# A change to a kernel

A Trainium2 kernel in Tile for eight cores. Each change is traced through the code before it is run; then its result is given, and at the end why.

## The inputs

From the reference program:

~~~python
kernel_name = 'mk_xattn_ffn_d1_seqx_r8_7d802f'
~~~

The reference program's inputs, by name, type and shape, before any split over the cores:

~~~text
x: bfloat16 [8, 56, 128]
ctx_768: bfloat16 [8, 1500, 96]
L0_xattn_Wq: bfloat16 [128, 512]
L0_xattn_Wk: bfloat16 [96, 512]
L0_xattn_Wv: bfloat16 [96, 512]
L0_xattn_Wout: bfloat16 [512, 128]
L0_xattn_bout: bfloat16 [128]
L0_ffn_clip_x: bfloat16 [1]
L0_ffn_clip_down: bfloat16 [1]
L0_ffn_w_gate: bfloat16 [352, 128]
L0_ffn_w_up: bfloat16 [352, 128]
L0_ffn_w_down: bfloat16 [128, 352]
~~~

## The kernel

This version passes the check below.

~~~python
import struct
from concourse import bass, mybir
from concourse.libnrt import PhysicalAddress, get_dma_mask_from_physical, logical_to_physical_core_id
F32 = mybir.dt.float32
BF = mybir.dt.bfloat16
FH = mybir.dt.float16
I32 = mybir.dt.int32
ALU = mybir.AluOpType
ACT = mybir.ActivationFunctionType
AX = mybir.AxisListType
ENG = mybir.EngineType
PSUM = bass.MemoryType.PSUM
N = 56
D = 128
CD = 96
H = 8
KP = 125
NJ = 12
EPS = 1e-5
HALF = 1536.0
HK = 700
TINY = 1e-18
ONES2 = struct.unpack("f", struct.pack("I", 0x3F803F80))[0]
SHIFT = 24.0
ZLO = 1.0
ZHI = 60000.0
CORES = 8
def input_shard_spec():
    batch = (("core_a", "core_b", "hbm"), None, None)
    return {"x": batch, "ctx_768": batch}
def kernel(tc, ins, outs):
    nc = tc.nc
    sb_cm = tc.tile_pool(name="sb", bufs=1)
    wk_cm = tc.tile_pool(name="wk", bufs=2)
    sim_cm = tc.tile_pool(name="ps_sim", bufs=4, space=PSUM)
    acc_cm = tc.tile_pool(name="ps_acc", bufs=2, space=PSUM)
    tp_cm = tc.tile_pool(name="ps_tp", bufs=2, space=PSUM)
    with sb_cm as sb, wk_cm as wk, sim_cm as ps_sim, acc_cm as ps_acc, tp_cm as ps_tp:
        kernel(nc, tc, ins, outs[0], sb, wk, ps_sim, ps_acc, ps_tp)
def kernel(nc, tc, ins, out, sb, wk, ps_sim, ps_acc, ps_tp):
    pe, act, dve, pool = nc.tensor, nc.scalar, nc.vector, nc.gpsimd
    def T(shape, dt, name):
        return sb.tile(shape, dt, name=name, tag=name)
    def PT(shape, dt, name):
        return ps_tp.tile(shape, dt, name=name, tag="tp")
    def PS(shape, dt, name):
        return ps_sim.tile(shape, dt, name=name, tag="sp")
    def PA(shape, dt, name):
        return ps_acc.tile(shape, dt, name=name, tag="acc")
    M1 = T([128, CORES, 1], F32, "M1")
    M2 = T([128, CORES, 1], F32, "M2")
    oall = T([N // 2, 7, 2, D], BF, "oall")
    warm = T([128, 128], BF, "warm")
    dve.memset(warm[:].bitcast(F32), 0.0)
    dve.memset(oall[:, 0:3].rearrange("n b t d -> n (b t d)").bitcast(F32), 0.0)
    identf = T([128, 128], F32, "identf")
    pool.memset(identf[:], 1.0)
    pool.affine_select(out=identf[:], in_=identf[:], pattern=[[-1, 128]], compare_op=ALU.is_equal,
                       fill=0.0, base=0, channel_multiplier=1)
    x_sb = T([N, D], BF, "x_sb")
    xp = T([N, D], BF, "xp")
    wq = T([D, 512], BF, "wq")
    wkk = T([CD, 512], BF, "wkk")
    ctx = T([KP, NJ, CD], BF, "ctx")
    wv = T([CD, 512], BF, "wv")
    wo = T([128, 4, D], BF, "wo")
    w2 = T([128, 6, D], BF, "w2")
    wd = T([D, 352], BF, "wd")
    bb = T([N, D], BF, "bb")
    clips = T([128, 2], BF, "clips")
    with tc.collective(replica_groups=[list(range(CORES))], shared_outs=[M1[:], M2[:], oall[:]], sems=3) as cc, \
            tc.manual_schedule(engines={ENG.PE, ENG.Activation, ENG.DVE, ENG.Pool, ENG.SP}):
        nc.sync.dma_start(out=x_sb[:], in_=ins["x"][0])
        ctx_src = ins["ctx_768"][0].rearrange("(p j) d -> p j d", j=NJ)
        act.dma_start(out=wkk[:], in_=ins["L0_xattn_Wk"][:, :])
        nc.sync.dma_start(out=wq[:], in_=ins["L0_xattn_Wq"][:, :])
        nc.sync.dma_start(out=ctx[:, 0:4, :], in_=ctx_src[:, 0:4, :])
        nc.sync.dma_start(out=ctx[:, 4:12, :], in_=ctx_src[:, 4:12, :])
        nc.sync.dma_start(out=wv[:], in_=ins["L0_xattn_Wv"][:, :])
        nc.sync.dma_start(out=wo[:], in_=ins["L0_xattn_Wout"].rearrange("(c p) d -> p c d", p=128))
        for t in range(2):
            nc.sync.dma_start(out=xp[28 * t:28 * t + 28, :], in_=ins["x"][0].rearrange("(e t) d -> t e d", t=2)[t])
        for k, nm in enumerate(("L0_ffn_w_gate", "L0_ffn_w_up")):
            src = ins[nm]
            nc.sync.dma_start(out=w2[:, 3 * k:3 * k + 2, :], in_=src[0:256, :].rearrange("(c p) d -> p c d", p=128))
            nc.sync.dma_start(out=w2[:, 3 * k + 2, :], in_=src[224:352, :])
        nc.sync.dma_start(out=wd[:], in_=ins["L0_ffn_w_down"][:, :])
        act.preload_act_table_set("natural_log_exp_and_others")
        epsc = T([N, 1], F32, "epsc")
        dve.memset(epsc[:], EPS)
        epsd = T([N, 1], F32, "epsd")
        dve.memset(epsd[:], EPS * D * D)
        ident = T([128, 128], BF, "ident")
        dve.tensor_copy(ident[:], identf[:])
        identh = T([128, 128], FH, "identh")
        dve.tensor_copy(identh[:], identf[:])
        ctxT = T([CD + 1, NJ * KP], BF, "ctxT")
        dve.memset(ctxT[CD:CD + 1, 0:HK].bitcast(F32), ONES2)
        qk = T([CD + 1, 8, N], FH, "qk")
        ones112 = T([112, 1], FH, "ones112")
        ctx1 = T([KP, NJ, 98], BF, "ctx1")
        pool.memset(qk[CD:CD + 1, :, :].rearrange("p h n -> p (h n)"), -SHIFT)
        pool.memset(ctx1[:, :, CD:98], 1.0)
        pool.dma_start(out=clips[:, 0:1], in_=ins["L0_ffn_clip_x"][:].partition_broadcast(128))
        pool.dma_start(out=clips[:, 1:2], in_=ins["L0_ffn_clip_down"][:].partition_broadcast(128))
        pool.dma_start(out=bb[:], in_=ins["L0_xattn_bout"][:].partition_broadcast(N))
        pool.memset(ones112[:], 1.0)
        def heat(n, pool_of=PT):
            wps = pool_of([128, 128], F32, "wps")
            for k in range(n):
                pe.matmul(wps[:], lhsT=warm[:], rhs=warm[:], start=True, stop=True)
        heat(23, PA)
        st = T([N, 6], F32, "st")
        dve.bn_stats(out=st[:], in_=x_sb[:])
        mv = T([N, 2], F32, "mv")
        dve.bn_aggr(out=mv[:], in_=st[:])
        dve.memset(ctxT[CD:CD + 1, HK:].bitcast(F32), ONES2)
        lv = T([N, 1], F32, "lv")
        act.activation(out=lv[:], in_=mv[:, 1:2], func=ACT.Ln, bias=epsc[:])
        rs = T([N, 1], F32, "rs")
        act.activation(out=rs[:], in_=lv[:], func=ACT.Exp, scale=-0.5)
        xn = T([N, D], FH, "xn")
        dve.tensor_scalar(out=xn[:], in0=x_sb[:], scalar1=mv[:, 0:1], scalar2=rs[:], op0=ALU.subtract, op1=ALU.mult)
        pwk = PT([128, 4, CD], BF, "pwk")
        for c in range(4):
            pe.transpose(pwk[:, c, :], wkk[:, 128 * c:128 * c + 128], ident[0:CD, 0:CD])
        wkT = T([128, 4, CD], BF, "wkT")
        act.copy(wkT[:], pwk[:])
        heat(4, PA)
        def ctx_group(g, pool_of):
            pc = pool_of([CD, 4, 128], BF, "pc%d" % g)
            for k in range(4):
                pe.transpose(pc[:, k, 0:KP], ctx[:, 4 * g + k, :], ident[0:KP, 0:KP])
            return pc
        def ctx_out(copy, g, pc):
            copy(ctxT[0:CD, 500 * g:500 * g + 500].rearrange("p (j n) -> p j n", j=4), pc[:, :, 0:KP])
        pxn = PT([D, N], FH, "pxn")
        pe.transpose(pxn[:], xn[:], identh[0:N, 0:N])
        xnT = T([D, N], FH, "xnT")
        dve.tensor_copy(xnT[:].rearrange("d (t e) -> d t e", t=2), pxn[:].rearrange("d (e t) -> d t e", t=2))
        dve.memset(oall[:, 3:7].rearrange("n b t d -> n (b t d)").bitcast(F32), 0.0)
        pc0 = ctx_group(0, PS)
        pool.tensor_copy(ctx1[:, 0:4, 0:CD], ctx[:, 0:4, :])
        pool.tensor_copy(ctx1[:, 4:12, 0:CD], ctx[:, 4:12, :])
        qT = T([128, 4, N], FH, "qT")
        pq = [PT([128, 2, N], F32, "pq%d" % k) for k in range(2)]
        for c in range(4):
            pe.matmul(pq[c // 2][:, c % 2, :], lhsT=wq[:, 128 * c:128 * c + 128], rhs=xnT[:], start=True, stop=True)
        for s in range(2):
            rows = slice(64 * s, 64 * s + 64)
            dve.tensor_copy(qT[rows, 0:2], pq[0][rows])
            act.copy(qT[rows, 2:4], pq[1][rows])
        pc1 = ctx_group(1, PS)
        ctx_out(act.copy, 0, pc0)
        def fold_k(s, pool_of):
            pqk = pool_of([CD, 4, N], F32, "pqk")
            for c in range(4):
                pe.matmul(pqk[:, c, :], lhsT=wkT[64 * s:64 * s + 64, c, :], rhs=qT[64 * s:64 * s + 64, c, :],
                          start=True, stop=True)
            dve.tensor_copy(qk[0:CD, 4 * s:4 * s + 4, :], pqk[:])
        fold_k(0, PA)
        pwv = PT([128, 4, CD], BF, "pwv")
        for c in range(4):
            pe.transpose(pwv[:, c, :], wv[:, 128 * c:128 * c + 128], ident[0:CD, 0:CD])
        wvT = T([128, 4, CD], BF, "wvT")
        pc2 = ctx_group(2, PT)
        ctx_out(act.copy, 1, pc1)
        ctx_out(dve.tensor_copy, 2, pc2)
        dve.tensor_copy(wvT[:], pwv[:])
        def sims(hf, i):
            sp = PS([KP, 448], F32, "sp")
            for k in range(2):
                j = 2 * i + k
                pe.matmul(sp[:, 224 * k:224 * k + 224], lhsT=ctxT[:, KP * j:KP * j + KP],
                          rhs=qk[:, 4 * hf:4 * hf + 4, :].rearrange("p c n -> p (c n)"), start=True, stop=True)
            pr = wk.tile([KP, 448], FH, name="pr", tag="pr", bufs=8)
            act.activation(out=pr[:], in_=sp[:], func=ACT.Exp, scale=0.125)
            return pr
        def pv(acc, pr, i):
            for k in range(2):
                j = 2 * i + k
                for c in range(2):
                    lo = 224 * k + 112 * c
                    pe.matmul(acc[:, c, :], lhsT=pr[:, lo:lo + 112], rhs=ctx1[:, j, 0:97],
                              start=(j == 0 and c == 0), stop=(j == NJ - 1), skip_group_check=True)
        on = [[T([112, CD], FH, "on%d%d" % (k, c)) for c in range(2)] for k in range(2)]
        ot = [[T([CD, 112], FH, "ot%d%d" % (k, c)) for c in range(2)] for k in range(2)]
        rz = T([112, 4], F32, "rz")
        zc = T([112, 4], F32, "zc")
        bad = T([112, 4], FH, "bad")
        def scale_rows(acc, hf):
            sl = slice(2 * hf, 2 * hf + 2)
            dve.reciprocal(rz[:, sl], acc[:, :, CD])
            dve.tensor_scalar(out=zc[:, sl], in0=acc[:, :, CD], scalar1=ZHI, scalar2=None, op0=ALU.min)
            for c in range(2):
                h = 2 * hf + c
                if c == 1:
                    check_rows(acc, hf)
                dve.tensor_tensor(out=on[hf][c][:], in0=acc[:, c, 0:CD], in1=rz[:, h:h + 1].to_broadcast([112, CD]), op=ALU.mult)
        def check_rows(acc, hf):
            sl = slice(2 * hf, 2 * hf + 2)
            dve.scalar_tensor_tensor(out=bad[:, sl], in0=zc[:, sl], scalar=ZLO, in1=acc[:, :, CD],
                                     op0=ALU.max, op1=ALU.not_equal)
        def flip(hf, c, copy):
            pot = PT([CD, 112], FH, "pot%d" % c)
            pe.transpose(pot[:], on[hf][c][:], identh[0:112, 0:112])
            copy(ot[hf][c][:], pot[:])
        wvo = [T([CD, 4, D], FH, "wvo%d" % k) for k in range(2)]
        def fold_o(s):
            pw = (PA if s == 0 else PT)([CD, 4, D], F32, "pw%d" % s)
            for c in range(4):
                pe.matmul(pw[:, c, :], lhsT=wvT[64 * s:64 * s + 64, c, :], rhs=wo[64 * s:64 * s + 64, c, :],
                          start=True, stop=True)
            dve.tensor_copy(wvo[s][:], pw[:])
        def project(py, hf, c):
            for s in range(2):
                pe.matmul(py[:], lhsT=ot[hf][c][:, N * s:N * s + N], rhs=wvo[hf][:, 2 * c + s, :],
                          start=(hf + c + s == 0), stop=(hf + c + s == 3))
        xb = T([N, D], F32, "xb")
        x1 = T([N, D], F32, "x1")
        xs = T([N, 1], F32, "xs")
        xcf = T([N, D + 2], F32, "xc")
        pool.memset(xcf[:, D:D + 2], TINY)
        xc = xcf[:, 0:D]
        sq = T([N, D], F32, "sq")
        ss = T([N, 1], F32, "ss")
        lv2 = T([N, 1], F32, "lv2")
        rs2 = T([N, 1], F32, "rs2")
        sd2 = T([N, 1], F32, "sd2")
        rmr = T([N, 1], F32, "rmr")
        rm0 = T([N, 1], F32, "rm0")
        rm1 = T([N, 1], F32, "rm1")
        def residual_ln(py):
            dve.scalar_tensor_tensor(out=x1[:], in0=py[:], scalar=1.0, in1=xb[:], op0=ALU.mult, op1=ALU.add,
                                     accum_out=xs[:])
            act.activation(out=sq[:], in_=x1[:], func=ACT.Square, bias=xs[:], scale=-float(D), accum_out=ss[:])
            dve.tensor_scalar(out=xc, in0=x1[:], scalar1=float(D), scalar2=xs[:], op0=ALU.mult, op1=ALU.subtract)
            act.activation(out=lv2[:], in_=ss[:], func=ACT.Ln, bias=epsd[:], scale=1.0 / D)
            dve.tensor_reduce(out=rm0[:], in_=xcf[:], axis=AX.X, op=ALU.max, apply_absolute_value=True)
            dve.reciprocal(rmr[:], rm0[:])
            act.activation(out=sd2[:], in_=lv2[:], func=ACT.Exp, scale=0.5)
            act.activation(out=rs2[:], in_=lv2[:], func=ACT.Exp, scale=-0.5)
        amax = T([128, 6], F32, "amax")
        wsc = T([128, 6], F32, "wsc")
        winv = T([128, 6], F32, "winv")
        w2q = T([128, 6, D], FH, "w2q")
        w2d = T([128, 6, D], FH, "w2d")
        w2T = [T([D, 3, 128], FH, "w2T%d" % k) for k in range(2)]
        chalf = T([128, N], FH, "chalf")
        pool.memset(chalf[:], -HALF)
        def gu_max():
            dve.tensor_reduce(out=amax[:], in_=w2[:], axis=AX.X, op=ALU.max, apply_absolute_value=True)
        def gu_scale():
            dve.tensor_scalar(out=wsc[:], in0=amax[:], scalar1=1.0 / 127.0, scalar2=None, op0=ALU.mult)
            dve.reciprocal(winv[:], wsc[:])
        def gu_quant(c):
            pool.tensor_scalar(out=w2q[:, c, :], in0=w2[:, c, :], scalar1=winv[:, c:c + 1], scalar2=HALF,
                              op0=ALU.mult, op1=ALU.add)
        def gu_dequant(c):
            pool.tensor_scalar(out=w2d[:, c, :], in0=w2q[:, c, :], scalar1=-HALF, scalar2=wsc[:, c:c + 1],
                              op0=ALU.add, op1=ALU.mult)
        dmax = T([D, 1], F32, "dmax")
        dsc = T([D, 1], F32, "dsc")
        dinv = T([D, 1], F32, "dinv")
        dt_ = T([D, 352], FH, "dt_")
        wdq = T([D, 352], FH, "wdq")
        wdT = T([128, 3, D], FH, "wdT")
        ce = T([128, 2], F32, "ce")
        ce1 = T([128, 2], F32, "ce1")
        sg = T([128, 2], F32, "sg")
        idsc = T([128, 2, 128], F32, "idsc")
        def d_max():
            dve.tensor_reduce(out=dmax[:], in_=wd[:], axis=AX.X, op=ALU.max, apply_absolute_value=True)
        def d_scale():
            dve.tensor_scalar(out=dsc[:], in0=dmax[:], scalar1=1.0 / 127.0, scalar2=None, op0=ALU.mult)
            dve.reciprocal(dinv[:], dsc[:])
        def d_quant():
            pool.tensor_scalar(out=dt_[:], in0=wd[:], scalar1=dinv[:], scalar2=HALF, op0=ALU.mult, op1=ALU.add)
            pool.tensor_scalar(out=wdq[:], in0=dt_[:], scalar1=-HALF, scalar2=dsc[:], op0=ALU.add, op1=ALU.mult)
        act.activation(out=ce[:], in_=clips[:], func=ACT.Exp, scale=-1.0)
        pool.tensor_tensor(out=xb[:], in0=xp[:], in1=bb[:], op=ALU.add)
        pool.tensor_scalar(out=ce1[:], in0=ce[:], scalar1=1.0, scalar2=127.0, op0=ALU.add, op1=ALU.mult)
        acc0 = PA([112, 2, CD + 1], F32, "acc0")
        pr = [None] * 12
        def S(i):
            pr[i] = sims(i // 6, i % 6)
        def PV(i):
            pv(acc0 if i < 6 else acc1, pr[i], i % 6)
        for i in range(4):
            S(i)
        fold_k(1, PT)
        fold_o(0)
        fold_o(1)
        gu_max()
        gu_scale()
        dve.reciprocal(sg[:], ce1[:])
        d_max()
        d_scale()
        for c in range(6):
            gu_quant(c)
        for c in range(6):
            gu_dequant(c)
        for i in range(6):
            S(i + 4)
            PV(i)
        scale_rows(acc0, 0)
        acc1 = PA([112, 2, CD + 1], F32, "acc1")
        S(10)
        PV(6)
        S(11)
        PV(7)
        PV(8)
        PV(9)
        PV(10)
        PV(11)
        scale_rows(acc1, 1)
        flip(0, 0, act.copy)
        flip(0, 1, act.copy)
        py = PA([N, D], F32, "py")
        project(py, 0, 0)
        flip(1, 0, dve.tensor_copy)
        pbad = PS([1, 4], F32, "pbad")
        pe.matmul(pbad[:], lhsT=ones112[:], rhs=bad[:], start=True, stop=True)
        flag = T([1, 1], I32, "flag")
        dve.tensor_reduce(out=flag[:], in_=pbad[:], axis=AX.X, op=ALU.max)
        flip(1, 1, dve.tensor_copy)
        project(py, 0, 1)
        project(py, 1, 0)
        project(py, 1, 1)
        for k in range(2):
            pool.tensor_scalar(out=idsc[:, k, :], in0=identf[:], scalar1=(ce1, sg)[k][:, k:k + 1], scalar2=1.0,
                              op0=ALU.mult, op1=ALU.mult)
            if k == 0:
                d_quant()
        unsafe = nc.values_load(flag[0:1, 0:1], engines=[ENG.PE, ENG.Activation, ENG.DVE])
        heat(17)
        residual_ln(py)
        with tc.If(unsafe > 0, preferred_fallthrough_block=False):
            mx2 = T([112, 4, 3], F32, "mx2")
            mx = T([112, 4], F32, "mx")
            mrow = T([112, 4, CD + 1], FH, "mrow")
            dve.memset(mrow[:], 0.0)
            for c in range(4):
                for k in range(3):
                    ma = PS([112, 500], F32, "ma")
                    pe.matmul(ma[:], lhsT=qk[0:CD, 2 * c:2 * c + 2, :].rearrange("p h n -> p (h n)"),
                              rhs=ctxT[0:CD, 500 * k:500 * k + 500], start=True, stop=True)
                    dve.tensor_reduce(out=mx2[:, c, k:k + 1], in_=ma[:], axis=AX.X, op=ALU.max)
            dve.tensor_reduce(out=mx[:], in_=mx2[:], axis=AX.X, op=ALU.max)
            dve.tensor_scalar(out=mrow[:, :, CD], in0=mx[:], scalar1=-1.0, scalar2=None, op0=ALU.mult)
            pmr = PT([CD + 1, 4, 112], FH, "pmr")
            for c in range(4):
                pe.transpose(pmr[:, c, :], mrow[:, c, :], identh[0:112, 0:112])
            dve.tensor_copy(qk[CD:CD + 1, :, :].rearrange("p h n -> p (h n)"),
                            pmr[CD:CD + 1, :, :].rearrange("p c n -> p (c n)"))
            for hf in range(2):
                accb = PA([112, 2, CD + 1], F32, "accb%d" % hf)
                for i in range(6):
                    pv(accb, sims(hf, i), i)
                scale_rows(accb, hf)
                for c in range(2):
                    flip(hf, c, dve.tensor_copy)
            pyb = PA([N, D], F32, "pyb")
            for k in range(4):
                project(pyb, k // 2, k % 2)
            residual_ln(pyb)
        dve.tensor_tensor(out=rm1[:], in0=rmr[:], in1=sd2[:], op=ALU.mult)
        heat(1)
        def broadcast(rm, P, op, name, M, k):
            prm = PT([128, P], F32, name + "p")
            pe.matmul(prm[:], lhsT=rm[:].to_broadcast([P, 128]), rhs=idsc[0:P, k, 0:P], start=True, stop=True)
            mine = T([128, 1], F32, name)
            dve.tensor_reduce(out=mine[:], in_=prm[:], axis=AX.X, op=op)
            return cc.remote_dma_broadcast_einops(M[:], mine[:], remote_sem=cc.sems[k], repeat="R p c -> S p R c")
        def chip(name, M, k, inc, op):
            cc.wait_inc(cc.sems[k], inc, acquire=[M[:]])
            r = T([128, 1], F32, name + "r")
            dve.tensor_reduce(out=r[:], in_=M[:], axis=AX.XY, op=op)
            return r
        def inverse(r, name):
            t = T([128, 1], F32, name)
            dve.reciprocal(t[:], r[:])
            return t
        def quant(dst, src, inv, shape, name):
            t = T(shape, F32, name + "t")
            dve.tensor_scalar(out=t[:], in0=src, scalar1=inv[:], scalar2=127.0, op0=ALU.mult, op1=ALU.min)
            dve.tensor_scalar(out=dst, in0=t[:], scalar1=-128.0, scalar2=HALF, op0=ALU.max, op1=ALU.add)
        x2 = T([N, D], F32, "x2")
        dve.tensor_scalar(out=x2[:], in0=xc, scalar1=rs2[:], scalar2=None, op0=ALU.mult)
        inc1 = broadcast(rm1, N, ALU.min, "m1", M1, 0)
        px2 = PT([D, N], F32, "px2")
        pe.transpose(px2[:], x2[:], identf[0:N, 0:N])
        act.preload_act_table_set("silu_and_others")
        x2T = T([D, N], F32, "x2T")
        act.copy(x2T[:], px2[:])
        for k, copy in enumerate((dve.tensor_copy, act.copy)):
            pw2 = PS([D, 3, 128], FH, "pw2%d" % k)
            for c in range(3):
                pe.transpose(pw2[:, c, :], w2d[:, 3 * k + c, :], identh[:])
            copy(w2T[k][:], pw2[:])
        pwd = PT([128, 3, D], FH, "pwd")
        for c, lo in enumerate((0, 128, 224)):
            pe.transpose(pwd[:, c, :], wdq[:, lo:lo + 128], identh[:])
        act.copy(wdT[:], pwd[:])
        pool.memset(wdT[0:32, 2, :], 0.0)
        heat(6, PS)
        pgu = [PS([128, 3, N], F32, "pg"), PS([128, 3, N], F32, "pu")]
        for k in range(2):
            for c in range(3):
                pe.matmul(pgu[k][:, c, :], lhsT=w2T[k][:, c, :], rhs=chalf[:], start=(c == 0), stop=False,
                          skip_group_check=True)
        heat(6, PS)
        inv1 = chip("a", M1, 0, inc1, ALU.min)
        xq = T([D, N], FH, "xq")
        quant(xq[:], x2T[:], inv1, [D, N], "qa")
        sx = inverse(inv1, "sx")
        for k in range(2):
            for c in range(3):
                pe.matmul(pgu[k][:, c, :], lhsT=w2T[k][:, c, :], rhs=xq[:], start=False, stop=(c == 2),
                          skip_group_check=True)
        sl = T([128, 3, N], F32, "sl")
        hh = T([128, 3, N], F32, "hh")
        act.activation(out=sl[:], in_=pgu[0][:], func=ACT.Silu, scale=sx[:])
        dve.tensor_tensor(out=hh[:], in0=pgu[1][:], in1=sl[:], op=ALU.mult)
        po = PT([N, D], F32, "po")
        for c in range(3):
            pe.matmul(po[:], lhsT=chalf[:], rhs=wdT[:, c, :], start=(c == 0), stop=False, skip_group_check=True)
        heat(12, PA)
        rmh = T([128, 1], F32, "rmh")
        dve.tensor_reduce(out=rmh[:], in_=hh[:], axis=AX.XY, op=ALU.max, apply_absolute_value=True)
        inc2 = broadcast(rmh, 128, ALU.max, "m2", M2, 1)
        heat(14, PA)
        sh = chip("b", M2, 1, inc2, ALU.max)
        inv2 = inverse(sh, "inv2")
        hq = T([128, 3, N], FH, "hq")
        hc = T([128, 3, N], F32, "hc")
        dve.tensor_scalar(out=hc[:], in0=hh[:], scalar1=inv2[:], scalar2=127.0, op0=ALU.mult, op1=ALU.min)
        for c in range(3):
            dve.tensor_scalar(out=hq[:, c, :], in0=hc[:, c, :], scalar1=-128.0, scalar2=HALF, op0=ALU.max, op1=ALU.add)
            pe.matmul(po[:], lhsT=hq[:, c, :], rhs=wdT[:, c, :], start=False, stop=(c == 2), skip_group_check=True)
        shx = T([128, 1], F32, "shx")
        dve.tensor_tensor(out=shx[:], in0=sh[:], in1=sx[:], op=ALU.mult)
        fin = T([N, D], BF, "fin")
        dve.scalar_tensor_tensor(out=fin[:], in0=po[:], scalar=shx[0:N, :], in1=x1[:], op0=ALU.mult, op1=ALU.add)
        for arm in tc.SwitchCoreId([ENG.Pool], n=512):
            rank = arm.logical % CORES
            base = arm.logical - rank
            def phys(r):
                return logical_to_physical_core_id((base + r) % 128, arm.node_id_4 & 1, trn_type="TRN2")
            root = phys(0)
            if rank == 0:
                total = sum(bin(get_dma_mask_from_physical(phys(r), root)).count("1") for r in range(1, CORES)) * 2
                cc.wait_inc(cc.sems[2], total, acquire=[oall[:]])
            else:
                for t in range(2):
                    cc.remote_dma(oall[:, rank - 1, t, :], fin[28 * t:28 * t + 28, :], remote_sem=cc.sems[2],
                                  pid=PhysicalAddress.from_phys(root).pnc, routing_id=arm.pa.rid,
                                  dma_engine_mask=get_dma_mask_from_physical(arm.pa.phys, root))
    for t, eng in enumerate((nc.sync, nc.scalar)):
        eng.dma_start(out=out[0].rearrange("(e t) d -> t e d", t=2)[t], in_=fin[28 * t:28 * t + 28, :])
    nc.sync.dma_start(out=out[1:8].rearrange("b (n t) d -> n b t d", t=2), in_=oall[:])
~~~

## The check

Each version is built for the chip and then run in the instruction-level simulator with its race detector on. The run must end, and the outputs must be finite and agree with the reference within bounds. A version can fail by a data race, a semaphore race, a deadlock, NaN or inf, wrong values, a read of memory that it has not written, or a refusal by the build. The simulator fills memory that was never written with NaN and refuses most reads of bytes that still belong to an earlier tile. Tile gives a tile its slot at its first write; tiles of one tag take their slots in the order in which the code first writes them, while other ready work may be reordered; a deadlock over slots is found when the kernel is built.

## Change 1, to the kernel above

~~~diff
--- before.py
+++ after.py
@@ -20,6 +20,7 @@
 HALF = 1536.0
 HK = 700
 TINY = 1e-18
+CH = 112
 ONES2 = struct.unpack("f", struct.pack("I", 0x3F803F80))[0]
 SHIFT = 24.0
 ZLO = 1.0
@@ -52,7 +53,7 @@
     oall = T([N // 2, 7, 2, D], BF, "oall")
     warm = T([128, 128], BF, "warm")
     dve.memset(warm[:].bitcast(F32), 0.0)
-    dve.memset(oall[:, 0:3].rearrange("n b t d -> n (b t d)").bitcast(F32), 0.0)
+    dve.memset(oall[:].rearrange("n b t d -> n (b t d)").bitcast(F32), 0.0)
     identf = T([128, 128], F32, "identf")
     pool.memset(identf[:], 1.0)
     pool.affine_select(out=identf[:], in_=identf[:], pattern=[[-1, 128]], compare_op=ALU.is_equal,
@@ -81,10 +82,11 @@
         for t in range(2):
             nc.sync.dma_start(out=xp[28 * t:28 * t + 28, :], in_=ins["x"][0].rearrange("(e t) d -> t e d", t=2)[t])
         for k, nm in enumerate(("L0_ffn_w_gate", "L0_ffn_w_up")):
-            src = ins[nm]
-            nc.sync.dma_start(out=w2[:, 3 * k:3 * k + 2, :], in_=src[0:256, :].rearrange("(c p) d -> p c d", p=128))
-            nc.sync.dma_start(out=w2[:, 3 * k + 2, :], in_=src[224:352, :])
-        nc.sync.dma_start(out=wd[:], in_=ins["L0_ffn_w_down"][:, :])
+            src = ins[nm][:, :]
+            nc.sync.dma_start(out=w2[:, 3 * k:3 * k + 3, :],
+                              in_=bass.AP(src.tensor, src.offset, [[D, 128], [CH * D, 3], [1, D]]))
+        for lo in (0, 176):
+            nc.sync.dma_start(out=wd[:, lo:lo + 176], in_=ins["L0_ffn_w_down"][:, lo:lo + 176])
         act.preload_act_table_set("natural_log_exp_and_others")
         epsc = T([N, 1], F32, "epsc")
         dve.memset(epsc[:], EPS)
@@ -114,13 +116,15 @@
         dve.bn_stats(out=st[:], in_=x_sb[:])
         mv = T([N, 2], F32, "mv")
         dve.bn_aggr(out=mv[:], in_=st[:])
-        dve.memset(ctxT[CD:CD + 1, HK:].bitcast(F32), ONES2)
         lv = T([N, 1], F32, "lv")
         act.activation(out=lv[:], in_=mv[:, 1:2], func=ACT.Ln, bias=epsc[:])
         rs = T([N, 1], F32, "rs")
         act.activation(out=rs[:], in_=lv[:], func=ACT.Exp, scale=-0.5)
         xn = T([N, D], FH, "xn")
-        dve.tensor_scalar(out=xn[:], in0=x_sb[:], scalar1=mv[:, 0:1], scalar2=rs[:], op0=ALU.subtract, op1=ALU.mult)
+        dve.tensor_scalar(out=xn[:], in0=x_sb[:], scalar1=mv[:, 0:1], scalar2=None, op0=ALU.subtract)
+        dve.memset(ctxT[CD:CD + 1, HK:].bitcast(F32), ONES2)
+        rsd = T([N, N], FH, "rsd")
+        dve.tensor_scalar(out=rsd[:], in0=identh[0:N, 0:N], scalar1=rs[:], scalar2=None, op0=ALU.mult)
         pwk = PT([128, 4, CD], BF, "pwk")
         for c in range(4):
             pe.transpose(pwk[:, c, :], wkk[:, 128 * c:128 * c + 128], ident[0:CD, 0:CD])
@@ -129,36 +133,43 @@
         heat(4, PA)
         def ctx_group(g, pool_of):
             pc = pool_of([CD, 4, 128], BF, "pc%d" % g)
-            for k in range(4):
+            ctx_flip(g, pc, range(4))
+            return pc
+        def ctx_flip(g, pc, ks):
+            for k in ks:
                 pe.transpose(pc[:, k, 0:KP], ctx[:, 4 * g + k, :], ident[0:KP, 0:KP])
-            return pc
         def ctx_out(copy, g, pc):
             copy(ctxT[0:CD, 500 * g:500 * g + 500].rearrange("p (j n) -> p j n", j=4), pc[:, :, 0:KP])
-        pxn = PT([D, N], FH, "pxn")
-        pe.transpose(pxn[:], xn[:], identh[0:N, 0:N])
+        pxn = PT([D, N], F32, "pxn")
+        pe.matmul(pxn[:], lhsT=xn[:], rhs=rsd[:], start=True, stop=True)
         xnT = T([D, N], FH, "xnT")
         dve.tensor_copy(xnT[:].rearrange("d (t e) -> d t e", t=2), pxn[:].rearrange("d (e t) -> d t e", t=2))
-        dve.memset(oall[:, 3:7].rearrange("n b t d -> n (b t d)").bitcast(F32), 0.0)
-        pc0 = ctx_group(0, PS)
+        pc0, pc1 = [PS([CD, 4, 128], BF, "pc%d" % g) for g in range(2)]
+        ctx_flip(0, pc0, (0, 1))
         pool.tensor_copy(ctx1[:, 0:4, 0:CD], ctx[:, 0:4, :])
         pool.tensor_copy(ctx1[:, 4:12, 0:CD], ctx[:, 4:12, :])
         qT = T([128, 4, N], FH, "qT")
         pq = [PT([128, 2, N], F32, "pq%d" % k) for k in range(2)]
         for c in range(4):
             pe.matmul(pq[c // 2][:, c % 2, :], lhsT=wq[:, 128 * c:128 * c + 128], rhs=xnT[:], start=True, stop=True)
-        for s in range(2):
+        ctx_flip(0, pc0, (2, 3))
+        def keep_q(s):
             rows = slice(64 * s, 64 * s + 64)
             dve.tensor_copy(qT[rows, 0:2], pq[0][rows])
             act.copy(qT[rows, 2:4], pq[1][rows])
-        pc1 = ctx_group(1, PS)
+        def fold_k(s, pqk):
+            for c in range(4):
+                pe.matmul(pqk[c], lhsT=wkT[64 * s:64 * s + 64, c, :], rhs=qT[64 * s:64 * s + 64, c, :],
+                          start=True, stop=True)
+        keep_q(0)
         ctx_out(act.copy, 0, pc0)
-        def fold_k(s, pool_of):
-            pqk = pool_of([CD, 4, N], F32, "pqk")
-            for c in range(4):
-                pe.matmul(pqk[:, c, :], lhsT=wkT[64 * s:64 * s + 64, c, :], rhs=qT[64 * s:64 * s + 64, c, :],
-                          start=True, stop=True)
-            dve.tensor_copy(qk[0:CD, 4 * s:4 * s + 4, :], pqk[:])
-        fold_k(0, PA)
+        ctx_flip(1, pc1, (0, 1))
+        pk = [PA([CD, 2, N], F32, "pk%d" % k) for k in range(2)]
+        fold_k(0, [pk[c // 2][:, c % 2, :] for c in range(4)])
+        dve.tensor_copy(qk[0:CD, 0:2, :], pk[0][:])
+        act.copy(qk[0:CD, 2:4, :], pk[1][:])
+        keep_q(1)
+        ctx_flip(1, pc1, (2, 3))
         pwv = PT([128, 4, CD], BF, "pwv")
         for c in range(4):
             pe.transpose(pwv[:, c, :], wv[:, 128 * c:128 * c + 128], ident[0:CD, 0:CD])
@@ -277,9 +288,7 @@
         def d_quant():
             pool.tensor_scalar(out=dt_[:], in0=wd[:], scalar1=dinv[:], scalar2=HALF, op0=ALU.mult, op1=ALU.add)
             pool.tensor_scalar(out=wdq[:], in0=dt_[:], scalar1=-HALF, scalar2=dsc[:], op0=ALU.add, op1=ALU.mult)
-        act.activation(out=ce[:], in_=clips[:], func=ACT.Exp, scale=-1.0)
         pool.tensor_tensor(out=xb[:], in0=xp[:], in1=bb[:], op=ALU.add)
-        pool.tensor_scalar(out=ce1[:], in0=ce[:], scalar1=1.0, scalar2=127.0, op0=ALU.add, op1=ALU.mult)
         acc0 = PA([112, 2, CD + 1], F32, "acc0")
         pr = [None] * 12
         def S(i):
@@ -288,18 +297,17 @@
             pv(acc0 if i < 6 else acc1, pr[i], i % 6)
         for i in range(4):
             S(i)
-        fold_k(1, PT)
+        pk1 = PT([CD, 4, N], F32, "pk")
+        fold_k(1, [pk1[:, c, :] for c in range(4)])
+        dve.tensor_copy(qk[0:CD, 4:8, :], pk1[:])
         fold_o(0)
         fold_o(1)
         gu_max()
         gu_scale()
-        dve.reciprocal(sg[:], ce1[:])
         d_max()
         d_scale()
         for c in range(6):
             gu_quant(c)
-        for c in range(6):
-            gu_dequant(c)
         for i in range(6):
             S(i + 4)
             PV(i)
@@ -314,6 +322,10 @@
         PV(10)
         PV(11)
         scale_rows(acc1, 1)
+        act.activation(out=ce[:], in_=clips[:], func=ACT.Exp, scale=-1.0)
+        pool.tensor_scalar(out=ce1[:], in0=ce[:], scalar1=1.0, scalar2=127.0, op0=ALU.add, op1=ALU.mult)
+        for c in range(6):
+            gu_dequant(c)
         flip(0, 0, act.copy)
         flip(0, 1, act.copy)
         py = PA([N, D], F32, "py")
@@ -332,6 +344,7 @@
                               op0=ALU.mult, op1=ALU.mult)
             if k == 0:
                 d_quant()
+        dve.reciprocal(sg[:], ce1[:])
         unsafe = nc.values_load(flag[0:1, 0:1], engines=[ENG.PE, ENG.Activation, ENG.DVE])
         heat(17)
         residual_ln(py)
@@ -399,10 +412,10 @@
                 pe.transpose(pw2[:, c, :], w2d[:, 3 * k + c, :], identh[:])
             copy(w2T[k][:], pw2[:])
         pwd = PT([128, 3, D], FH, "pwd")
-        for c, lo in enumerate((0, 128, 224)):
+        for c, lo in enumerate((0, CH, 2 * CH)):
             pe.transpose(pwd[:, c, :], wdq[:, lo:lo + 128], identh[:])
         act.copy(wdT[:], pwd[:])
-        pool.memset(wdT[0:32, 2, :], 0.0)
+        pool.memset(wdT[0:128 - CH, 1:3, :], 0.0)
         heat(6, PS)
         pgu = [PS([128, 3, N], F32, "pg"), PS([128, 3, N], F32, "pu")]
         for k in range(2):
~~~

### Trace

1. The hunks in order.
   - `CH = 112` is a new constant.
   - The zeroing of `oall` becomes one early DVE memset; the later memset of blocks 3:7 goes.
   - `w2` loads through a hand-built DRAM access pattern; `wd` loads in two column halves.
   - `xn` loses its factor `rs`; a new `rsd` [56, 56] FH takes it; the memset of `ctxT[CD:CD + 1, HK:]` moves a few lines down.
   - `ctx_flip` splits the transposes; `pxn` becomes an F32 matmul result; `pc0`, `pc1` are allocated together (tag "sp").
   - `keep_q` and `fold_k` are split; `pk0`, `pk1` use tag "acc".
   - `ce` and `ce1` leave their early place.
   - The second fold uses a "tp" tile `pk`; `dve.reciprocal(sg[:], ce1[:])` and the `gu_dequant` loop leave their place.
   - `ce`, `ce1` and `gu_dequant` return after `scale_rows(acc1, 1)`.
   - `dve.reciprocal(sg[:], ce1[:])` returns just before `unsafe = nc.values_load(...)`.
   - The `wdT` chunks start at 0, 112, 224; the zeroed part becomes `wdT[0:16, 1:3, :]`.

2. `oall`. The memset covers 7*2*128 = 1792 bf16, 896 fp32 words, an even view. It sits before the collective block opens, ahead of every remote write and of the final read. All 28 partitions are covered. Closed.

3. `w2`. The pattern `[[D, 128], [CH * D, 3], [1, D]]` reads row 112c + p. First element p=0,c=0 is row 0; middle p=5,c=1 is row 117; last p=127,c=2 is row 351, the final row of 352. The destination `w2[:, 3 * k:3 * k + 3, :]` has shape 128 x 3 x 128, equal counts. The stepping of rows is on the DRAM side, so the partition rule for SBUF operands is not touched. In bounds.

4. `wd`. Halves 0:176 and 176:352 cover all 352 columns once, and `d_max` reads the whole tile afterwards. Closed by the two bounds.

5. Do the overlapped chunks still sum to the right product? Chunk 0 holds hidden rows 0..127, chunk 1 rows 112..239, chunk 2 rows 224..351. Duplicates are 112..127 (chunk 1, p 0..15) and 224..239 (chunk 2, p 0..15). `wdT[0:128 - CH, 1:3, :]` zeroes exactly those 16 partitions in chunks 1 and 2. The copy `act.copy(wdT[:], pwd[:])` precedes the memset in code, so a tracked write-after-write orders them. The row maximum over `hh` sees duplicates only, which changes no maximum. Consistent.

6. LayerNorm by matmul. `lhsT=xn[:]` is [56, 128] and `rhs=rsd[:]` is [56, 56]; the result xn.T @ diag(rs) is [128, 56] in F32, 224 bytes per partition, within one bank. Both operands are FH. `identh` is written in full earlier by DVE, and `rs` by ScalarE before `rsd`. The row scale lands on column n of the transposed tile, as wanted. The extra fp16 rounding of `rs` is of order 2^-11. Closed by the shapes.

7. The moved memset of `ctxT[CD:CD + 1, HK:]`: still before any `sims`, which is the first reader of row 96. Closed.

8. PSUM slots. Tag "sp" has 4: `pc0` is first written by `ctx_flip(0, pc0, (0, 1))`, `pc1` by `ctx_flip(1, pc1, (0, 1))`, then the `sp` tiles. `ctx_out(act.copy, 0, pc0)` comes after the transposes (2, 3) of group 0, so all four blocks are written before the copy. Likewise `ctx_out(act.copy, 1, pc1)` follows group 1's second half.

9. Tag "tp" has 2: `pwk`, `pxn`, `pq0`, `pq1`, `pwv`, `pc2`, `pk`, `pw1`. Could `pwv` wait for `pq0` for ever? The last reader of `pq0` is in `keep_q(1)`, which is coded before the `pwv` transposes; that reader takes its data only from the `pq` matmuls, and the DVE copy of `pk[0]` coded before it waits for `fold_k(0)`, all already earlier on TensorE. No cycle.

10. Tag "acc" has 2: two `wps`, then `pk0`, `pk1`, then `pw0` in `fold_o(0)`, then `acc0` at `PV(0)`. `pk0` is read by DVE and `pk1` by ScalarE, each before the next holder's first write in code. TensorE's `fold_k(0, ...)` needs `qT` rows 0..63 from `keep_q(0)` alone. The two engines read two separate banks. Does the second half find its data? `fold_k(1, ...)` reads rows 64..127, written by `keep_q(1)`, before `S(6)` reads `qk[0:CD, 4:8]`. Closed.

11. `ce`, `ce1`. `clips` is loaded by the Pool DMAs; the Exp comes before `silu_and_others` is preloaded, so the table set named for it still applies. `ce1` is written on Pool before the `idsc` loop. `gu_dequant` reads `w2q` and `wsc`, both earlier, and fills `w2d` before the `pw2` transposes. Fine.

12. `sg`. Its only writer anywhere is `dve.reciprocal(sg[:], ce1[:])`. Its reader is `scalar1=(ce1, sg)[k][:, k:k + 1]` inside `for k in range(2)`. At k=0 the scalar is `ce1[:, 0:1]`, then `d_quant()` runs. At k=1 the scalar is `sg[:, 1:2]`. Where does the reciprocal now stand? After the `if k == 0: d_quant()` body, at the indentation of `unsafe = ...`, that is outside and after the loop. Is there an earlier write of `sg`? The former one, between `gu_scale()` and `d_max()`, is removed, and `sg = T([128, 2], F32, "sg")` only names the tile.

13. Could scheduling rescue that read? Dependencies come from code order: the read at k=1 precedes the write, so the write becomes a write-after-read that waits for Pool. With `tc.manual_schedule` over DVE and Pool the order is also kept per engine. So the Pool instruction for `idsc[:, 1, :]` reads 128 fp32 values of a tile without any write, and without a slot at that point, since a slot comes at the first write. On every schedule the bytes are unwritten. The multiplication would carry NaN into `idsc[:, 1, :]`, then into `prm` of the second broadcast, but the unwritten read itself is met first.

14. Ranking. The remaining hunks close. The read of `sg[:, 1:2]` ahead of its sole writer is certain and does not depend on timing. The forecast is a failure on a read of never-written memory; a refusal at build time of the slotless read or NaN downstream are the lesser variants of the same fault.

Verdict before the run: it reads memory that it has not written, or goes out of bounds (chance of passing: 3 in 100).

### Result

The version read memory that it had not written, or went out of bounds.

~~~text
concourse.bass_interp.WorkerFailure: Worker process crashed during simulation: 1 (exit code 1), 2 (exit code 1), 3 (exit code 1), 4 (exit code 1), 5 (exit code 1), 6 (exit code 1), 7 (exit code 1), 8 (exit code 1)
Worker 1 raised RuntimeError: Attempt to read data for sbuf tensor sg_309 (id: 81) accessed memory that's uninitialized
(The other workers' errors are in this exception's `raised`, and on stderr.)
~~~

## Trying a fix

Steps 12 and 13 found this fault. The tensor `sg_309` (id 81) named by worker 1 is the tile `sg`, read by Pool at k=1 as `sg[:, 1:2]` ahead of its only writer. The repair needs that reciprocal after `ce1` and before the `idsc` loop.

~~~diff
--- before.py
+++ after.py
@@ -340,4 +340,5 @@
         project(py, 1, 0)
         project(py, 1, 1)
+        dve.reciprocal(sg[:], ce1[:])
         for k in range(2):
             pool.tensor_scalar(out=idsc[:, k, :], in0=identf[:], scalar1=(ce1, sg)[k][:, k:k + 1], scalar2=1.0,
@@ -345,5 +346,4 @@
             if k == 0:
                 d_quant()
-        dve.reciprocal(sg[:], ce1[:])
         unsafe = nc.values_load(flag[0:1, 0:1], engines=[ENG.PE, ENG.Activation, ENG.DVE])
         heat(17)
~~~

The reciprocal now writes `sg` before Pool reads it, and `ce1` is complete by then. The new edge makes Pool wait for DVE after `flip(1, 1, dve.tensor_copy)`; that DVE work needs nothing from the `idsc` loop, so no cycle forms. No tile or slot is added. What remains is a fault hidden behind the first: the fp16 rounding of `rs` in `rsd`, or the new order of PSUM tiles. Both appear sound, so passing is likely. Chance of passing: 90 in 100.

The patched version passed the check.

The run confirms that the moved reciprocal closes the fault and that nothing behind it fails the check; the patched version was not run on a chip. The patch cures the fault and gives up only the reciprocal's late place: Pool's trip k=0 and `d_quant()` need no `sg`, so the reciprocal had to come only before the read at k=1, not before the whole loop. Right after the `ce1` write would also order it correctly. The other hunks passed only together, so none is proven alone.

## Why change 1 failed

The check's own text gives the rule: a version can fail by a read of memory that it has not written. Dependencies follow the order of the code, so a later writer can only be made to wait for an earlier reader; it cannot feed it. Before the change, the reciprocal stood between `gu_scale()` and `d_max()`, after the `ce1` write and well ahead of the loop.

A chip would be harmed too (not run): the code itself puts leftover bytes of SBUF into `idsc[:, 1, :]`, which multiplies the second broadcast's maximum and so the quantization scale of `hh`. Nothing there depends on the checker.

The trace in hindsight. The forecast was right. Steps 12 and 13 decided it, and both hold.

The first result settles the doubt of step 14 whether the build would refuse the read: the program was built and stopped in simulation. The patched version's pass settles the other hunks together, and for the simulator only.

To carry over. When a change moves a write of a tile, find every reader of the bytes written, including one chosen by an index such as `(ce1, sg)[k]` in a loop, and check that the write each reader needs still comes before it in the code.
